# Decoder layer: self-attention, masked cross-attention, top-2 mixture of experts

A Trainium2 kernel in raw Bass, and a series of changes to it. Each change is traced through the code, then its result is given.

The kernel takes 64 batches in 16 groups of four and pipelines self-attention, cross-attention with a null key, and top-2 routing across the groups. The sync engine loads and stores, the tensor engine multiplies and transposes into PSUM, the scalar engine empties PSUM and takes exponentials, the vector engine does masks, residuals and routing, and GPSIMD does the reciprocal square roots, several of the high and low splits and the scatter of routed rows. A second phase runs 40 tiles of 512 routed rows through eight experts, two experts per `expert_pair`, and a last phase combines the rows per token. Engines are ordered by counted semaphores, and steps that depend on each other within the vector or GPSIMD queue are ordered by `Chain.link`, which waits for each linked instruction to complete, by a wait on a semaphore that the earlier step raises, or by a wait on a semaphore that another engine raises behind such a wait.

## The inputs

The reference program's inputs, by name, type and shape:

~~~text
x: float32 [64, 128, 128]
ctx_768: float32 [64, 120, 96]
mask_BxS2_bf1: bool [64, 120]
L0_attn_Wq: float32 [128, 128]
L0_attn_Wk: float32 [128, 128]
L0_attn_Wv: float32 [128, 128]
L0_xattn_g_norm: float32 [128]
L0_xattn_null_kv: float32 [2, 64]
L0_xattn_Wq: float32 [128, 1024]
L0_xattn_Wkv: float32 [96, 2048]
L0_xattn_Wout: float32 [1024, 128]
L0_xattn_g_out: float32 [128]
L0_ffn_Wg: float32 [8, 128]
L0_ffn_W1: float32 [8, 128, 512]
L0_ffn_W2: float32 [8, 256, 128]
~~~

## The kernel

This version passes the check below. Parts that the changes do not touch are left out, as marked.

~~~python
from contextlib import ExitStack
import concourse.bass as bass
from concourse import mybir
F32 = mybir.dt.float32
F32R = mybir.dt.float32r
BF16 = mybir.dt.bfloat16
I32 = mybir.dt.int32
U8 = mybir.dt.uint8
ALU = mybir.AluOpType
ACT = mybir.ActivationFunctionType
AX_X = mybir.AxisListType.X
B, T, D = 64, 128, 128
S2, C = 120, 96
H, E = 16, 64
KEYS = S2 + 1
CA = C + 2
NULL_ROW, MASK_ROW = C, C + 1
GB = 4
NG = B // GB
HH = H // 2
HB = HH // 2
X, K2, FI = 8, 2, 256
TOKENS = B * T
CAP = int(TOKENS * K2 * 1.25 / X)
SLOTS = X * CAP
SG = 512
GPX = CAP // SG
MASKED = -float(2 ** 100)
SKIP = float(2 * SLOTS)
EPS = 1e-5
BANK = 512
assert CAP % SG == 0 and GPX % 2 == 1
class Chain:
    def __init__(self, eng, sem):
        self.eng, self.sem, self.n, self.loop = eng, sem, 0, None
    def enter(self, i, start, per):
        self.loop = (i, start, per, self.n)
    def leave(self, turns):
        i, start, per, n0 = self.loop
        assert self.n - n0 == per, (self.n - n0, per)
        self.n, self.loop = n0 + per * turns, None
    def link(self, ins):
        ins.then_inc(self.sem, 1)
        self.n += 1
        if self.loop is None:
            self.eng.wait_ge(self.sem, self.n)
        else:
            i, start, per, _ = self.loop
            self.eng.wait_ge(self.sem, i * per + (self.n - start * per))
def wait(eng, sem, value):
    if not isinstance(value, int) or value > 0:
        eng.wait_ge(sem, value)
def decoder(nc, x, ctx_in, mask, wq_s, wk_s, wv_s, g_norm, null_kv, wq_c, wkv, wout, g_out, wg, w1, w2, out):
    with ExitStack() as stack:
        def sb(name, shape, dt=F32):
            return stack.enter_context(nc.sbuf_tensor(name, shape, dt))
        def pair(name):
            return stack.enter_context(nc.psum_tensor(name, [128, 2, BANK], F32))
        def sem(name):
            return stack.enter_context(nc.semaphore(name))
        xs_d = nc.dram_tensor("routed_rows", [SLOTS, D], F32, kind="Internal").ap()
        ys_d = nc.dram_tensor("expert_rows", [SLOTS, D], F32, kind="Internal").ap()
        x2_d = nc.dram_tensor("tokens_x2", [TOKENS, D], F32, kind="Internal").ap()
# ... lines 64 to 106 left out
        A = [sb(f"A{i}", [CA, H, T]) for i in range(2)]
        V = [sb(f"V{i}", [KEYS, H, E + 1]) for i in range(2)]
        top = sb("top", [T, 2, HB])
        shifted = [sb(f"shifted{i}", [T, 2, HB, KEYS]) for i in range(2)]
        P = [sb(f"P{i}", [T, H, KEYS]) for i in range(2)]
        PT = sb("PT", [KEYS, HH, T])
        rec = sb("rec", [T, 2, HB])
        O = sb("O", [T, H, E])
        OT = sb("OT", [128, 8, T])
# ... lines 116 to 145 left out
        with ExitStack() as early:
            def eb(name, shape, dt=F32):
                return early.enter_context(nc.sbuf_tensor(name, shape, dt))
# ... lines 149 to 174 left out
        def live(g, k):
            if not isinstance(g, int):
                return True, True, True, True
            c = GB * g + k
            return c < B, 1 <= c <= B, 2 <= c < B + 2, c + 1 < B
        def more(g):
            return not isinstance(g, int) or g + 1 < NG
        def routes(g):
            return not isinstance(g, int) or 1 <= g <= NG
        def all_groups(eng, group, chain=None, links=0):
            group(0)
            group(1)
# ... lines 187 to 194 left out
        def alone(eng):
            eng.sem_inc(s["waited"], 1)
        def heads4(ps, rows, width):
            return ps[:rows, :, 0:HB * width].rearrange("p b (h e) -> p b h e", h=HB)
        @block.sync
        def _(sp):
            sp.dma_start(x_raw[:], x[0:GB].rearrange("b t d -> t b d")).then_inc(s["x_in"], 16)
            for dst, src in ((wq_a[:], wq_s), (wk_a[:], wk_s), (wv_self[:], wv_s), (wq_sb[:], wq_c),
# ... lines 203 to 205 left out
                             (w2_all[:], w2.rearrange("e (i p) d -> p e i d", p=128))):
                sp.dma_start(dst, src).then_inc(s["weights_in"], 16)
            sp.wait_ge(s["zero_set"], 1)
            sp.dma_start(ctx_rows[0:S2, :, 0:C], ctx_in[0:GB].rearrange("b j c -> j b c")).then_inc(s["ctx_in"], 16)
            for dst, kv in ((wk_aug, 0), (wv_aug, 1)):
                sp.dma_start(dst[NULL_ROW:NULL_ROW + 1, :].rearrange("o (h e) -> o h e", h=H),
                             null_kv[kv:kv + 1, :].unsqueeze(1).broadcast_to([1, H, E])).then_inc(s["small_in"], 16)
            sp.dma_start(g_col[:], g_norm.rearrange("(d o) -> d o", o=1)).then_inc(s["small_in"], 16)
            sp.dma_start(g_out_bc[:], g_out.rearrange("(o d) -> o d", o=1).broadcast_to([T, D])).then_inc(s["small_in"], 16)
            sp.dma_start(wg_sb[:], wg).then_inc(s["small_in"], 16)
            sp.dma_start(mask_u8[:], mask).then_inc(s["mask_in"], 16)
            rows = 2048 * 128 // D
            for z in range(SLOTS // rows):
                sp.dma_start(xs_d[z * rows:(z + 1) * rows].rearrange("(p r) d -> p (r d)", p=128), zeros[:]).then_inc(s["xs_zeroed"], 16)
            sp.wait_ge(s["r1_done"], 1)
            sp.dma_start(x_raw[:], x[GB:2 * GB].rearrange("b t d -> t b d")).then_inc(s["x_in"], 16)
            def group(g):
                def batches(dram, i):
                    part = dram[i * GB:(i + 1) * GB] if isinstance(i, int) else dram[bass.ds(i * GB, GB)]
                    return part.rearrange("b j c -> j b c")
                if more(g):
                    sp.wait_ge(s["ctxT_done"], g + 1)
                    sp.dma_start(ctx_rows[0:S2, :, 0:C], batches(ctx_in, g + 1)).then_inc(s["ctx_in"], 16)
                if routes(g):
                    sp.wait_ge(s["x2_done"], g)
                    at_row = (g - 1) * (GB * T)
                    rows2 = x2_d[at_row:at_row + GB * T] if isinstance(g, int) else x2_d[bass.ds(at_row, GB * T)]
                    sp.dma_start(rows2.rearrange("(b t) d -> t b d", t=T), x2[:]).then_inc(s["x2_saved"], 16)
                if not isinstance(g, int) or g + 2 < NG:
                    sp.wait_ge(s["r1_done"], g + 2)
                    sp.dma_start(x_raw[:], batches(x, g + 2)).then_inc(s["x_in"], 16)
# ... lines 237 to 242 left out
            group(NG)
            sp.wait_ge(s["scattered"], 16 * 2 * GB * NG)
            def rows_of(dram, t):
                part = dram[t * SG:(t + 1) * SG] if isinstance(t, int) else dram[bass.ds(t * SG, SG)]
                return part.rearrange("(p r) d -> p r d", p=128)
            def expert_pair(i):
                for u in range(2 * GPX):
                    t = 2 * GPX * i + u
                    if not isinstance(t, int) or t >= 2:
                        sp.wait_ge(s["xgT_done"], t - 1)
                    sp.dma_start(xg[u % 2][:], rows_of(xs_d, t)).then_inc(s[f"xg_in{u % 2}"], 16)
                    if not isinstance(t, int) or t >= 2:
                        sp.wait_ge(s["y_kept"], t - 1)
                        sp.dma_start(rows_of(ys_d, t - 2), yg[u % 2][:]).then_inc(s[f"yg_out{u % 2}"], 16)
# ... lines 257 to 259 left out
            for t in (X * GPX - 2, X * GPX - 1):
                sp.wait_ge(s["y_kept"], t + 1)
                sp.dma_start(rows_of(ys_d, t), yg[t % 2][:]).then_inc(s[f"yg_out{t % 2}"], 16)
            sp.wait_ge(s["x2_saved"], 16 * NG)
            def tokens_of(dram, t):
                part = dram[t * GB * T:(t + 1) * GB * T] if isinstance(t, int) else dram[bass.ds(t * (GB * T), GB * T)]
                return part.rearrange("(b t) d -> t b d", t=T)
# ... lines 267 to 280 left out
            for u in range(2):
                sp.wait_ge(s[f"out_saved{u}"], 16 * NG // 2)
                sp.wait_ge(s[f"yg_out{u}"], 16 * X * GPX // 2)
        @block.gpsimd
        def _(pool):
# ... lines 286 to 293 left out
            chain.link(pool.memset(neg_half[:], -0.5))
            pool.memset(taken[:], 0.0).then_inc(s["zero_set"], 1)
            for t in (ident, causal, row_bias):
                chain.link(pool.memset(t[:], 0.0))
# ... lines 298 to 311 left out
            pool.memset(top[:], 0.0).then_inc(s["consts"], 1)
            def rsqrt(dst, var, plus):
                alone(pool)
                chain.link(pool.tensor_scalar(plus, var, EPS, None, ALU.add))
                return pool.tensor_tensor(dst, plus, neg_half[:, 0:dst.shape[1]], ALU.pow)
            def self_norm(g):
                pool.wait_ge(s["r1_var"], g + 1)
                var = mv1[:, :, 1]
                chain.link(rsqrt(rs1[:], var, lnt[:, 0, :]))
                chain.link(pool.tensor_tensor(lnt[:, 1, :], rs1[:], rs1[:], ALU.mult))
                chain.link(pool.tensor_tensor(lnt[:, 2, :], lnt[:, 1, :], var, ALU.mult))
                rsqrt(rn1[:, 1, :], lnt[:, 2, :], lnt[:, 0, :]).then_inc(s["x1_rstd"], 1)
            def split(hi, lo, whole, done):
                alone(pool)
                chain.link(pool.tensor_copy(hi, whole))
                alone(pool)
                pool.tensor_tensor(lo, whole, hi.bitcast(F32), ALU.subtract).then_inc(done, 1)
            def split_x1T(g):
                pool.wait_ge(s["x1T_kept"], g + 1)
                split(x1T_hi[:], x1T_lo[:], x1T[:], s["x1T_split"])
            def split_ctxT(g):
                pool.wait_ge(s["ctxT_kept"], g + 1)
                split(ctxT_hi[:], ctxT_lo[:], ctxT[:], s["ctxT_split"])
            split_ctxT(0)
            self_norm(0)
            split_x1T(0)
            pool.wait_ge(s["xs_zeroed"], 16 * (SLOTS // 2048))
            def group(g):
                for k in range(GB):
                    c, p, q, n = live(g, k)
                    if q:
                        pool.wait_ge(s["out_var"], GB * g + (k - 1))
                        rsqrt(rs_o[:], mv_o[:, 1:2], lne_o[:]).then_inc(s["out_rstd"], 1)
                    if k == 0 and (not isinstance(g, int) or g >= 2):
                        pool.wait_ge(s["slots_done"], g - 1)
                        alone(pool)
                        for b in range(GB):
                            for j in range(2):
                                pool.indirect_dma_start(
                                    out=xs_d, out_offset=bass.IndirectOffsetOnAxis(ap=slot[:, j, b:b + 1], axis=0),
                                    in_=x2[:, b, :], in_offset=None, bounds_check=SLOTS - 1,
                                    oob_is_err=False).then_inc(s["scattered"], 16)
                    if k == 1 and routes(g):
                        pool.wait_ge(s["r2_var"], g)
                        rsqrt(rs2[:], mv2[:, :, 1], lne2[:]).then_inc(s["x2_rstd"], 1)
                    if k == 1 and (not isinstance(g, int) or g < NG):
                        pool.wait_ge(s["r2_done"], GB * g) if routes(g) else None
                        alone(pool)
                        pool.tensor_copy(x1_late[:], x1[:, 1:GB, :]).then_inc(s["x1_saved"], 1)
                    if k == 2 and more(g):
                        self_norm(g + 1)
                    if k == 2 and more(g):
                        split_x1T(g + 1)
                    if k == 3 and more(g):
                        split_ctxT(g + 1)
            all_groups(pool, group, chain, POOL_LINKS)
            pool.wait_ge(s["slots_done"], NG)
            for b in range(GB):
                for j in range(2):
                    pool.indirect_dma_start(
                        out=xs_d, out_offset=bass.IndirectOffsetOnAxis(ap=slot[:, j, b:b + 1], axis=0),
                        in_=x2[:, b, :], in_offset=None, bounds_check=SLOTS - 1,
                        oob_is_err=False).then_inc(s["scattered"], 16)
            def expert_pair(i):
                for u in range(2):
                    e = 2 * i + u
                    if not isinstance(e, int) or e >= 2:
                        pool.wait_ge(s["y_done"], GPX * e - GPX)
                    one = (lambda t: t[:, e]) if isinstance(e, int) else (lambda t: t[:, bass.ds(e, 1)])
                    whole = one(w1_all) if isinstance(e, int) else one(w1_all).rearrange("p o f -> p (o f)")
                    down = one(w2_all) if isinstance(e, int) else one(w2_all).rearrange("p o i d -> p (o i) d")
                    alone(pool)
                    chain.link(pool.tensor_copy(w2_e[u][:], down))
                    split(w1_hi[u][:], w1_lo[u][:], whole, s["w_split"])
# ... lines 386 to 390 left out
            for u in range(2):
                pool.wait_ge(s[f"yg_out{u}"], 16 * X * GPX // 2)
            def token_pair(i):
                for u in range(2):
# ... lines 395 to 411 left out
        def _(act):
            def copy(dst, src, **kw):
                return nc.scalar.activation(dst, src, ACT.Copy, **kw)
            act.wait_ge(s["setup_T"], 1)
            copy(wqT_a[:], ps_s[:, 0, 0:128])
            copy(wkT_a[:], ps_s[:, 0, 128:256])
            copy(wgT[:], ps_s[:, 0, 256:256 + X]).then_inc(s["setup_Ts"], 1)
            act.wait_ge(s["setup_T"], 2)
            copy(wqT[:].rearrange("p j d -> p (j d)"), ps_0[:].rearrange("p b n -> p (b n)")).then_inc(s["setup_Ts"], 1)
            act.wait_ge(s["setup_T"], 3)
            copy(wkT[:].rearrange("p (b j) c -> p b j c", b=2), heads4(ps_1, 128, CA)).then_inc(s["setup_Ts"], 1)
            def self_xT(g):
                act.wait_ge(s["xT_done"], g + 1)
                copy(xT[:].rearrange("p b t -> p (b t)"), ps_t[:, 0, :]).then_inc(s["xT_kept"], 1)
            def self_AV(g):
                act.wait_ge(s["sA_done"], g + 1)
                copy(sA[:].rearrange("p b t -> p (b t)"), ps_t[:, 0, :]).then_inc(s["sA_kept"], 1)
                act.wait_ge(s["sV_done"], g + 1)
                copy(sV[:].rearrange("p b t -> p (b t)"), ps_t[:, 1, :]).then_inc(s["sV_kept"], 1)
            def self_exp(g):
                act.wait_ge(s["sS_masked"], g + 1)
                for b in range(GB):
                    last = nc.scalar.activation(sP[:, b, :], sS[:, b, :], ACT.Exp, bias=s_nmax[:, b:b + 1],
                                                accum_out=s_sum[:, b:b + 1])
                last.then_inc(s["sP_done"], 1)
            def self_PT(g):
                act.wait_ge(s["sPT_done"], g + 1)
                copy(sPT[:].rearrange("p b t -> p (b t)"), ps_t[:, 1, :]).then_inc(s["sPT_kept"], 1)
            def turn_x1(g):
                act.wait_ge(s["x1T_done"], g + 1)
                copy(x1T[:].rearrange("p b t -> p (b t)"), ps_t[:, 0, :]).then_inc(s["x1T_kept"], 1)
            def turn_ctx(g):
                act.wait_ge(s["ctxT_done"], g + 1)
                copy(ctxT[:].rearrange("p b j -> p (b j)"), ps_t[:CA, 0, 0:GB * KEYS]).then_inc(s["ctxT_kept"], 1)
            def keep_A(n, par, half):
                act.wait_ge(s["a_done"], n * 2 + (half + 1))
                nc.scalar.activation(A[par][:, HH * half:HH * (half + 1), :].rearrange("p h t -> p (h t)"),
                                     ps_0[:CA].rearrange("p b n -> p (b n)"), ACT.Identity,
                                     bias=row_bias[:, 0:1]).then_inc(s["a_kept"], 1)
# ... lines 451 to 458 left out
            def exp_half(cnt, k, half):
                act.wait_ge(s["shifted_done"], cnt + (half + 1))
                nc.scalar.activation(P[k % 2][:, HH * half:HH * (half + 1), :].rearrange("p h j -> p (h j)"),
                                     shifted[half][:].rearrange("p b h j -> p (b h j)"), ACT.Exp,
                                     scale=(rn1[:, 0, k:k + 1])).then_inc(s["probs_done"], 1)
            def keep_PT(cnt, half):
                act.wait_ge(s["PT_done"], cnt + (half - 1))
                copy(PT[:].rearrange("p h t -> p (h t)"), ps_t[:KEYS].rearrange("p b n -> p (b n)")).then_inc(s["PT_kept"], 1)
            def group(g):
                for k in range(GB):
                    c, p, q, n = live(g, k)
                    cnt = 2 * GB * g + 2 * k
                    if k == 0 and c:
                        act.wait_ge(s["x1_rstd"], g + 1)
                        if p:
                            act.wait_ge(s["probs_done"], cnt)
                        copy(rn1[:, 0, :], rn1[:, 1, :]).then_inc(s["act_chain"], 1)
                        act.wait_ge(s["act_chain"], g + 1)
                    if c:
                        act.wait_ge(s["v_done"], GB * g + (k + 1))
                        copy(V[k % 2][:, :, 0:E], ps_1[:KEYS].rearrange("p b (h e) -> p (b h) e", e=E)).then_inc(s["v_kept"], 1)
                    if p:
                        keep_PT(cnt, 0)
                    if c:
                        exp_half(cnt, k, 0)
                    if n:
                        keep_A(GB * g + (k + 1), (k + 1) % 2, 0)
                    if k == 0 and more(g):
                        self_xT(g + 1)
                    if k == 1 and more(g):
                        self_exp(g + 1)
                    if k == 2 and routes(g):
                        act.wait_ge(s["x2T_done"], g)
                        copy(x2T[:].rearrange("p b t -> p (b t)"), ps_t[:, 1, :]).then_inc(s["x2T_kept"], 1)
                    if k == 3 and routes(g):
                        act.wait_ge(s["dlt_done"], g)
                        nc.scalar.activation(ex[:], dlt[:], ACT.Exp).then_inc(s["ex_done"], 1)
                    if p:
                        keep_PT(cnt, 1)
                    if n:
                        keep_A(GB * g + (k + 1), (k + 1) % 2, 1)
                    if k == 0 and more(g):
                        self_AV(g + 1)
                    if k == 1 and more(g):
                        self_PT(g + 1)
                    if k == 2 and more(g):
                        turn_x1(g + 1)
                    if k == 3 and more(g):
                        turn_ctx(g + 1)
                    if p:
                        act.wait_ge(s["OT_done"], GB * g + k)
                        copy(OT[:].rearrange("p j t -> p (j t)"), ps_1[:].rearrange("p b n -> p (b n)")).then_inc(s["OT_kept"], 1)
                    if c:
                        exp_half(cnt, k, 1)
            all_groups(act, group)
            def rows_hi(t):
                act.wait_ge(s["xgT_done"], t + 1)
                copy(xgT_hi[:], ps_t[:, 0, :]).then_inc(s["xg_hi_kept"], 1)
            def expert_pair(i):
                for u in range(2 * GPX):
                    t = 2 * GPX * i + u
                    rows_hi(t)
                    act.wait_ge(s["inp_done"], t + 1)
                    if not isinstance(t, int) or t >= 1:
                        act.wait_ge(s["hid_done"], t)
                    nc.scalar.activation(act_u[:], ps_0[:], ACT.Gelu).then_inc(s["gelu_done"], 1)
                    if not isinstance(t, int) or t >= 1:
                        keep_y(t - 1, (u - 1) % 2)
            def keep_y(t, par):
                act.wait_ge(s["y_done"], t + 1)
                if not isinstance(t, int) or t >= 2:
                    act.wait_ge(s[f"yg_out{par}"], store_count(t - 2, par))
                copy(yg[par][:].rearrange("p r d -> p (r d)"), ps_s[:, 0, :]).then_inc(s["y_kept"], 1)
            def store_count(t, par):
                return t * 8 + (16 - 8 * par)
            expert_pair(0)
            with act.Fori(1, X // 2) as i:
                expert_pair(i)
            keep_y(X * GPX - 1, 1)
        @block.vector
        def _(dve):
            chain = Chain(dve, s["dve_chain"])
            v = nc.vector
            dve.wait_ge(s["mask_in"], 16)
            chain.link(v.tensor_copy(mask_f[:], mask_u8[:]))
            v.tensor_scalar(mask_f[:], mask_f[:], 1.0, -MASKED, ALU.subtract, ALU.mult).then_inc(s["setup_mask"], 1)
            dve.wait_ge(s["setup_qk"], 1)
            v.tensor_scalar(wqk[:], ps_s[:, 1, 0:D], float(D) ** -0.5, None, ALU.mult).then_inc(s["setup_done"], 1)
            dve.wait_ge(s["setup_T"], 4)
            chain.link(v.tensor_copy(maskT[:], ps_s[:S2, 1, 128:128 + B]))
            def mask_col(g):
                src = maskT[:, GB * g:GB * (g + 1)] if isinstance(g, int) else maskT[:, bass.ds(g * GB, GB)]
                v.tensor_scalar(ctx_rows[0:S2, :, MASK_ROW], src, 1.0, None, ALU.mult).then_inc(s["mask_col"], 1)
            dve.wait_ge(s["zero_set"], 1)
            mask_col(0)
            dve.wait_ge(s["small_in"], 16 * 5)
            dve.wait_ge(s["weights_in"], 16 * 9)
            for half in range(2):
                dve.wait_ge(s["setup_G"], half + 1)
                ps = ps_0 if half == 0 else ps_1
                whole = zeros[:, 0:HH * CA].rearrange("p (i b c) -> p b i c", b=2, c=CA)
                if half == 0:
                    dve.wait_ge(s["xs_zeroed"], 16 * (SLOTS // 2048))
                chain.link(v.tensor_scalar(whole, heads4(ps, D, CA), g_col[:, 0:1], float(E) ** -0.5, ALU.mult, ALU.mult))
                flat = zeros[:, 0:HH * CA]
                hi = G_hi[:, HH * half:HH * (half + 1), :].rearrange("p h c -> p (h c)")
                lo = G_lo[:, HH * half:HH * (half + 1), :].rearrange("p h c -> p (h c)")
                chain.link(v.tensor_copy(hi, flat))
                chain.link(v.tensor_tensor(lo, flat, hi.bitcast(F32), ALU.subtract))
            chain.link(v.tensor_copy(wv_hi[:], wv_aug[:]))
            v.tensor_tensor(wv_lo[:], wv_aug[:], wv_hi[:].bitcast(F32), ALU.subtract).then_inc(s["setup_Gs"], 1)
            def self_mask(g):
                dve.wait_ge(s["sS_done"], g + 1)
                chain.link(v.tensor_tensor(sS[:], ps_t[:, 0, :].rearrange("p (b t) -> p b t", b=GB),
                                           causal[:].unsqueeze(1).broadcast_to([T, GB, T]), ALU.add))
                v.tensor_reduce(s_nmax[:], sS[:], AX_X, ALU.max, negate=True).then_inc(s["sS_masked"], 1)
            def self_residual(g):
                dve.wait_ge(s["sPV_done"], g + 1)
                dve.wait_ge(s["x_in"], g * 16 + 16)
                chain.link(v.reciprocal(s_rec[:], s_sum[:]))
                for b in range(GB):
                    last = v.scalar_tensor_tensor(r1[:, b, :], ps_t[:, 0, T * b:T * (b + 1)], s_rec[:, b:b + 1],
                                                  x_raw[:, b, :], ALU.mult, ALU.add)
                last.then_inc(s["r1_done"], 1)
                dve.wait_ge(s["r1_done"], g + 1)
# ... lines 584 to 590 left out
            def self_apply(g):
                dve.wait_ge(s["x1_rstd"], g + 1)
                for b in range(GB):
                    last = v.tensor_scalar(x1[:, b, :], r1[:, b, :], mv1[:, b, 0:1], rs1[:, b:b + 1],
                                           ALU.subtract, ALU.mult)
                last.then_inc(s["x1_done"], 1)
# ... lines 597 to 607 left out
            def scale_heads(cnt, half):
# ... lines 609 to 611 left out
                dst = O[:, HH * half:HH * (half + 1), :].rearrange("p (b h) e -> p b h e", b=2)
                v.tensor_tensor(dst, heads[:, :, :, 0:E], rec[:].unsqueeze(3).broadcast_to([T, 2, HB, E]),
                                ALU.mult).then_inc(s["heads_scaled"], 1)
            def route_top2(g):
                dve.wait_ge(s["logits_done"], g)
                L = ps_t[:, 1, 0:GB * X].rearrange("p (b e) -> p b e", b=GB)
                revs = rev[:].unsqueeze(1).broadcast_to([T, GB, X])
                for j in range(2):
                    src = L if j == 0 else L2[:]
                    chain.link(v.tensor_reduce(m12[:, j, :], src, AX_X, ALU.max))
                    chain.link(v.tensor_tensor(eq[:], src, m12[:, j, :].unsqueeze(2).broadcast_to([T, GB, X]), ALU.is_equal))
                    chain.link(v.tensor_tensor(eq[:], eq[:], revs, ALU.mult))
                    chain.link(v.tensor_reduce(r12[:, j, :], eq[:], AX_X, ALU.max))
                    chain.link(v.tensor_tensor(oh[:, j], r12[:, j, :].unsqueeze(2).broadcast_to([T, GB, X]), revs, ALU.is_equal))
                    if j == 0:
                        v.scalar_tensor_tensor(L2[:], oh[:, 0], MASKED, L, ALU.mult, ALU.add).then_inc(s["logits_read"], 1)
                        dve.wait_ge(s["logits_read"], g)
                v.tensor_tensor(picked[:], oh[:, 0], oh[:, 1], ALU.add).then_inc(s["picked_done"], 1)
                v.tensor_tensor(dlt[:], m12[:, 1, :], m12[:, 0, :], ALU.subtract).then_inc(s["dlt_done"], 1)
            def route_ranks(g):
                dve.wait_ge(s["rank_done"], g)
                ranks = ps_t[:, 1, 0:(GB + 1) * X].rearrange("p (b e) -> p b e", e=X)
                chain.link(v.tensor_tensor(pos[:], ranks[:, 0:GB, :], taken[:].unsqueeze(1).broadcast_to([T, GB, X]), ALU.add))
                v.tensor_tensor(taken[:], taken[:], ranks[:, GB, :], ALU.add).then_inc(s["rank_read"], 1)
            def route_slots(g):
                dve.wait_ge(s["ex_done"], g)
                dve.wait_ge(s["rank_read"], g)
                chain.link(v.tensor_scalar(gate[:, 0, :], ex[:], 1.0, None, ALU.add))
                chain.link(v.tensor_tensor(at[:], oh[:], pos[:].unsqueeze(1).broadcast_to([T, 2, GB, X]), ALU.mult))
                chain.link(v.reciprocal(gate[:, 0, :], gate[:, 0, :]))
                chain.link(v.tensor_reduce(place[:], at[:], AX_X, ALU.add))
                chain.link(v.tensor_tensor(gate[:, 1, :], ex[:], gate[:, 0, :], ALU.mult))
                v.tensor_scalar(first[:], r12[:], -float(CAP), float(X * CAP), ALU.mult, ALU.add)
                chain.link(v.tensor_scalar(over[:], place[:], float(CAP), None, ALU.is_ge))
                chain.link(v.tensor_tensor(slot_f[:], first[:], place[:], ALU.add))
                v.scalar_tensor_tensor(slot[:], over[:], SKIP, slot_f[:], ALU.mult, ALU.add).then_inc(s["slots_done"], 1)
                dst = (lambda t: t[:, g - 1, :].rearrange("p (j b) -> p j b", j=2)) if isinstance(g, int) else \
                    (lambda t: t[:, bass.ds(g - 1, 1), :].rearrange("p o (j b) -> p (o j) b", j=2))
                chain.link(v.scalar_tensor_tensor(dst(back_all), place[:], float(CAP - 1), first[:], ALU.min, ALU.add))
                chain.link(v.tensor_scalar(over[:], over[:], -1.0, 1.0, ALU.mult, ALU.add))
                chain.link(v.tensor_tensor(dst(gate_all), over[:], gate[:], ALU.mult))
            def group(g):
                for k in range(GB):
                    c, p, q, n = live(g, k)
                    cnt = 2 * GB * g + 2 * k
                    if c:
                        shift(c, cnt, 0, p)
                    if k == 3 and routes(g):
                        route_top2(g)
                    if q:
                        dve.wait_ge(s["wout_done"], GB * g + (k - 1))
                        chain.link(v.bn_stats(st_o[:], ps_0[:, 0, 0:D]))
                        alone(dve)
                        v.bn_aggr(mv_o[:], st_o[:]).then_inc(s["out_var"], 1)
                        dve.wait_ge(s["out_var"], GB * g + (k - 1))
                        v.scalar_tensor_tensor(centred[:], ps_0[:, 0, 0:D], mv_o[:, 0:1], g_out_bc[:], ALU.subtract,
                                               ALU.mult).then_inc(s["out_centred"], 1)
                    if p:
                        scale_heads(cnt, 0)
                    if q:
                        dve.wait_ge(s["out_rstd"], GB * g + (k - 1))
                        dve.wait_ge(s["out_centred"], GB * g + (k - 1))
                        if k == 3:
                            dve.wait_ge(s["x1_saved"], g + 1)
                        res = x1[:, 0, :] if k == 2 else x1_of(g, k)
                        j = (k + 2) % GB
                        v.scalar_tensor_tensor(r2[:, j, :], centred[:], rs_o[:, 0:1], res, ALU.mult,
                                               ALU.add).then_inc(s["r2_done"], 1)
                        dve.wait_ge(s["r2_done"], GB * g + (k - 1))
                        chain.link(v.bn_stats(st_o[:], r2[:, j, :]))
                        alone(dve)
                        last = v.bn_aggr(mv2[:, j, :], st_o[:])
                        if k == 1:
                            last.then_inc(s["r2_var"], 1)
                        else:
                            chain.link(last)
                    if k == 1 and more(g):
                        self_mask(g + 1)
                    if k == 2 and more(g):
                        self_residual(g + 1)
                    if k == 3 and routes(g):
# ... lines 693 to 700 left out
                    if k == 1 and routes(g):
# ... lines 702 to 708 left out
                        last.then_inc(s["x2_done"], 1)
                    if k == 2 and more(g):
                        dve.wait_ge(s["x1_saved"], g + 1)
                        self_apply(g + 1)
                    if k == 3 and routes(g):
                        route_slots(g)
            def x1_of(g, k):
                return x1_late[:, {3: 0, 0: 1, 1: 2}[k], :]
            all_groups(dve, group, chain, DVE_LINKS)
            def rows_lo(t):
                dve.wait_ge(s["xg_hi_kept"], t + 1)
                v.tensor_tensor(xgT_lo[:], ps_t[:, 0, :], xgT_hi[:].bitcast(F32), ALU.subtract).then_inc(s["xg_lo_kept"], 1)
            def expert_pair(i):
                for u in range(2 * GPX):
                    t = 2 * GPX * i + u
                    rows_lo(t)
                    dve.wait_ge(s["gates_done"], t + 1)
                    dve.wait_ge(s["gelu_done"], t + 1)
                    v.tensor_tensor(hid[u % 2][:], act_u[:], ps_1[:], ALU.mult).then_inc(s["hid_done"], 1)
            expert_pair(0)
            with dve.Fori(1, X // 2) as i:
                expert_pair(i)
            def set_idx(t, u):
                src = (lambda a: a[:, t, :]) if isinstance(t, int) else (lambda a: a[:, bass.ds(t, 1), :].rearrange("p o n -> p (o n)"))
                if not isinstance(t, int) or t >= 2:
                    dve.wait_ge(s[f"y_back{u}"], back_count(t - 2, u))
                v.tensor_scalar(idx[u][:], src(back_all), 1.0, None, ALU.mult).then_inc(s["idx_set"], 1)
            def back_count(t, u):
                return t * (8 * GB * 2) + (16 * 2 * GB - 8 * GB * 2 * u)
            set_idx(0, 0)
            def token_pair(i):
                for u in range(2):
                    t = 2 * i + u
                    if not (isinstance(t, int) and t + 1 >= NG):
                        set_idx(t + 1, (u + 1) % 2)
                    gates = gate_all[:, t, :] if isinstance(t, int) else gate_all[:, bass.ds(t, 1), :].rearrange("p o n -> p (o n)")
                    chain.link(v.tensor_scalar(gate_t[:], gates, 1.0, None, ALU.mult))
                    dve.wait_ge(s[f"y_back{u}"], back_count(t, u))
                    dve.wait_ge(s[f"x2_back{u}"], t * 8 + (16 - 8 * u))
                    for j in range(2):
                        for b in range(GB):
                            last = v.scalar_tensor_tensor(r3[:, b, :], yb[u][:, j, b, :], gate_t[:, j * GB + b:j * GB + b + 1],
                                                          (x2b[u] if j == 0 else r3)[:, b, :], ALU.mult, ALU.add)
                        chain.link(last)
                    for b in range(GB):
# ... lines 754 to 773 left out
        def _(pe):
            mm = nc.tensor.matmul
            def turn(dst, src):
                rows = src.shape[0]
                return nc.tensor.transpose(dst, src, ident[:rows, :rows])
            def mm3(dst, a, b):
                mm(dst, a[0], b[0], start=True, stop=False)
                mm(dst, a[1], b[0], start=False, stop=False)
                return mm(dst, a[0], b[1], start=False, stop=True)
            pe.wait_ge(s["consts"], 1)
            pe.wait_ge(s["weights_in"], 16 * 9)
            pe.wait_ge(s["small_in"], 16 * 5)
            turn(ps_s[:, 0, 0:128], wq_a[:])
# ... lines 787 to 808 left out
            def self_xT(g):
                pe.wait_ge(s["x_in"], g * 16 + 16)
                for b in range(GB):
                    last = turn(ps_t[:, 0, T * b:T * (b + 1)], x_raw[:, b, :])
                last.then_inc(s["xT_done"], 1)
            def self_AV(g):
                pe.wait_ge(s["xT_kept"], g + 1)
                mm(ps_t[:, 0, :], wqk[:], xT[:].rearrange("p b t -> p (b t)"), start=True, stop=True).then_inc(s["sA_done"], 1)
                for b in range(GB):
                    last = mm(ps_t[:, 1, T * b:T * (b + 1)], xT[:, b, :], wv_self[:], start=True, stop=True)
                last.then_inc(s["sV_done"], 1)
            def self_S(g):
                pe.wait_ge(s["sA_kept"], g + 1)
                for b in range(GB):
                    last = mm(ps_t[:, 0, T * b:T * (b + 1)], sA[:, b, :], xT[:, b, :], start=True, stop=True)
                last.then_inc(s["sS_done"], 1)
            def self_PT(g):
                pe.wait_ge(s["sP_done"], g + 1)
                for b in range(GB):
                    last = turn(ps_t[:, 1, T * b:T * (b + 1)], sP[:, b, :])
                last.then_inc(s["sPT_done"], 1)
            def self_PV(g):
                pe.wait_ge(s["sPT_kept"], g + 1)
                pe.wait_ge(s["sV_kept"], g + 1)
                for b in range(GB):
                    last = mm(ps_t[:, 0, T * b:T * (b + 1)], sPT[:, b, :], sV[:, b, :], start=True, stop=True)
                last.then_inc(s["sPV_done"], 1)
            def turn_x1(g):
                pe.wait_ge(s["x1_done"], g + 1)
                for b in range(GB):
                    last = turn(ps_t[:, 0, T * b:T * (b + 1)], x1[:, b, :])
                last.then_inc(s["x1T_done"], 1)
            def turn_ctx(g):
                pe.wait_ge(s["ctx_in"], g * 16 + 16)
                pe.wait_ge(s["mask_col"], g + 1)
                for b in range(GB):
                    last = turn(ps_t[:CA, 0, KEYS * b:KEYS * (b + 1)], ctx_rows[:, b, :])
                last.then_inc(s["ctxT_done"], 1)
            def project(n, k, half):
                for i in range(HH):
                    h = HH * half + i
                    last = mm3(ps_0[:CA, i // HB, T * (i % HB):T * (i % HB + 1)], (G_hi[:, h, :], G_lo[:, h, :]),
                               (x1T_hi[:, k, :], x1T_lo[:, k, :]))
                last.then_inc(s["a_done"], 1)
# ... lines 853 to 869 left out
            def scores(k, half):
                for i in range(HH):
                    h = HH * half + i
                    last = mm(ps_s[:, i // HB, KEYS * (i % HB):KEYS * (i % HB + 1)], A[k % 2][:, h, :], ctxT[:, k, :],
                              start=True, stop=True)
                last.then_inc(s["scores_done"], 1)
            def turn_probs(k, half):
                for i in range(HH):
                    last = turn(ps_t[:KEYS, i // HB, T * (i % HB):T * (i % HB + 1)], P[k % 2][:, HH * half + i, :])
                last.then_inc(s["PT_done"], 1)
            def weigh(k, half):
                for i in range(HH):
                    last = mm(ps_1[:, i // HB, (E + 1) * (i % HB):(E + 1) * (i % HB + 1)], PT[:, i, :],
                              V[k % 2][:, HH * half + i, :], start=True, stop=True)
                last.then_inc(s["pv_done"], 1)
            def group(g):
                for k in range(GB):
# ... lines 887 to 907 left out
                    if k == 0:
                        pe.wait_ge(s["ctxT_kept"], g + 1) if more(g - 1) else None
                        if routes(g - 1):
                            pe.wait_ge(s["rank_read"], g - 1)
# ... lines 912 to 1021 left out
            def down(t, u):
                e = u // GPX
                pe.wait_ge(s["hid_done"], t + 1)
                if not isinstance(t, int) or t >= 1:
                    pe.wait_ge(s["y_kept"], t)
                for r in range(4):
                    for j in range(2):
                        last = mm(ps_s[:, 0, D * r:D * (r + 1)], hid[u % 2][:, j, 128 * r:128 * (r + 1)], w2_e[e][:, j, :],
                                  start=(j == 0), stop=(j == 1))
                last.then_inc(s["y_done"], 1)
            def expert_pair(i):
                for u in range(2 * GPX):
                    t = 2 * GPX * i + u
                    turn_rows(t, u)
                    if u % GPX == 0:
                        pe.wait_ge(s["w_split"], 2 * i + (u // GPX + 1))
                    up(t, u)
                    if not isinstance(t, int) or t >= 1:
                        down(t - 1, (u - 1) % (2 * GPX))
            expert_pair(0)
            with pe.Fori(1, X // 2) as i:
                expert_pair(i)
            down(X * GPX - 1, 2 * GPX - 1)
POOL_LINKS = 12
DVE_LINKS = 51
_INS = ["x", "ctx_768", "mask_BxS2_bf1", "L0_attn_Wq", "L0_attn_Wk", "L0_attn_Wv", "L0_xattn_g_norm",
        "L0_xattn_null_kv", "L0_xattn_Wq", "L0_xattn_Wkv", "L0_xattn_Wout", "L0_xattn_g_out",
        "L0_ffn_Wg", "L0_ffn_W1", "L0_ffn_W2"]
def kernel(**inputs):
    import numpy as _np
    import concourse.bacc as _bacc
    from concourse import mybir as _mybir
    from concourse.bass_utils import run_bass_kernel_spmd as _run
    nc = _bacc.Bacc("TRN2", target_bir_lowering=False, num_devices=1)
    arrays, args = {}, []
    for name in _INS:
        a = _np.ascontiguousarray(inputs[name])
        arrays[f"in_{name}_dram"] = a
        args.append(nc.dram_tensor(f"in_{name}_dram", a.shape, _mybir.dt.from_np(a.dtype), kind="ExternalInput").ap())
    args.append(nc.dram_tensor("out_0_dram", (B, T, D), F32, kind="ExternalOutput").ap())
# ... lines 1062 to 1065 left out
~~~

## The check

Each version is built for the chip and then run in the instruction-level simulator with its race detector on. The run must end, and the outputs must be finite and agree with the reference within bounds. A version can fail by a data race (a PSUM bank conflict among them), a semaphore race, a deadlock, NaN or inf, wrong values, a read of memory that it has not written, or a refusal by the build. The simulator fills memory that was never written with NaN and refuses most reads of bytes that still belong to an earlier tile.

## Change 1, to the kernel above

~~~diff
--- before.py
+++ after.py
@@ -354,7 +354,7 @@
                     if k == 1 and routes(g):
                         pool.wait_ge(s["r2_var"], g)
                         rsqrt(rs2[:], mv2[:, :, 1], lne2[:]).then_inc(s["x2_rstd"], 1)
-                    if k == 1 and (not isinstance(g, int) or g < NG):
+                    if k == 1 and more(g):
                         pool.wait_ge(s["r2_done"], GB * g) if routes(g) else None
                         alone(pool)
                         pool.tensor_copy(x1_late[:], x1[:, 1:GB, :]).then_inc(s["x1_saved"], 1)
@@ -672,7 +672,7 @@
                         dve.wait_ge(s["out_rstd"], GB * g + (k - 1))
                         dve.wait_ge(s["out_centred"], GB * g + (k - 1))
                         if k == 3:
-                            dve.wait_ge(s["x1_saved"], g + 1)
+                            dve.wait_ge(s["x1_saved"], g + 1) if more(g) else None
                         res = x1[:, 0, :] if k == 2 else x1_of(g, k)
                         j = (k + 2) % GB
                         v.scalar_tensor_tensor(r2[:, j, :], centred[:], rs_o[:, 0:1], res, ALU.mult,
~~~

The GPSIMD copy of `x1` into `x1_late`, and the vector engine's `k == 3` wait on `x1_saved`, now take place only where `more(g)` is true. Two things are to be checked: whether `x1_late` holds the right group's rows at every read through `x1_of`, and whether every value of `x1_saved` that is still waited for is reached.

At `k == 1` of group g, GPSIMD copies `x1[:, 1:GB, :]` into `x1_late`. `x1_of` reads slice 0 at `k == 3` of group g, then slices 1 and 2 at k = 0 and k = 1 of group g + 1. NG is 16, so `more(15)` tests 16 < 16 and is false, as it must be to stop `self_norm(g + 1)` after the last group. Group 15 therefore makes no copy, and `x1_late` keeps group 14's rows, batches 57, 58 and 59. The residuals of batch 61 (group 15, k = 3) and of batches 62 and 63 (group 16, where `live` still sets q for c = 64 and 65) are taken from those rows.

`x1_saved` now receives 15 increments, from groups 0 to 14. Its two waits, at `k == 3` and before `self_apply(g + 1)`, both stand under `more(g)`, so the highest value asked for is 15. Every wait is met.

Nothing parks and `x1_late` holds written, ordered data, so the program finishes with three batches of `r2` built on the wrong residual.

Verdict: it gives wrong values.

Result: the version gave wrong values.

~~~text
output 0 (64, 128, 128): relative error 2.841e-01 (under 2e-2 is asked for); farthest at (61, 31, 60): -2.3044917583465576 for 3.573348045349121
~~~

## Change 2, to the kernel above

~~~diff
--- before.py
+++ after.py
@@ -556,11 +556,9 @@
             for half in range(2):
                 dve.wait_ge(s["setup_G"], half + 1)
                 ps = ps_0 if half == 0 else ps_1
-                whole = zeros[:, 0:HH * CA].rearrange("p (i b c) -> p b i c", b=2, c=CA)
-                if half == 0:
-                    dve.wait_ge(s["xs_zeroed"], 16 * (SLOTS // 2048))
+                flat = shifted[0][:].rearrange("p b h j -> p (b h j)")[:, 0:HH * CA]
+                whole = flat.rearrange("p (i b c) -> p b i c", b=2, c=CA)
                 chain.link(v.tensor_scalar(whole, heads4(ps, D, CA), g_col[:, 0:1], float(E) ** -0.5, ALU.mult, ALU.mult))
-                flat = zeros[:, 0:HH * CA]
                 hi = G_hi[:, HH * half:HH * (half + 1), :].rearrange("p h c -> p (h c)")
                 lo = G_lo[:, HH * half:HH * (half + 1), :].rearrange("p h c -> p (h c)")
                 chain.link(v.tensor_copy(hi, flat))
@@ -721,13 +719,16 @@
             def expert_pair(i):
                 for u in range(2 * GPX):
                     t = 2 * GPX * i + u
-                    rows_lo(t)
                     dve.wait_ge(s["gates_done"], t + 1)
                     dve.wait_ge(s["gelu_done"], t + 1)
                     v.tensor_tensor(hid[u % 2][:], act_u[:], ps_1[:], ALU.mult).then_inc(s["hid_done"], 1)
+                    if not (isinstance(t, int) and t + 1 == X * GPX):
+                        rows_lo(t + 1)
+            rows_lo(0)
             expert_pair(0)
-            with dve.Fori(1, X // 2) as i:
+            with dve.Fori(1, X // 2 - 1) as i:
                 expert_pair(i)
+            expert_pair(X // 2 - 1)
             def set_idx(t, u):
                 src = (lambda a: a[:, t, :]) if isinstance(t, int) else (lambda a: a[:, bass.ds(t, 1), :].rearrange("p o n -> p (o n)"))
                 if not isinstance(t, int) or t >= 2:
~~~

The setup stages G in `shifted[0]` instead of `zeros` without the vector engine's wait on `xs_zeroed`, and `rows_lo(t + 1)` now follows tile t's `hid` product, with the first call and last pair outside the loop. Two things are to be checked: whether `shifted[0]` is large enough and free until `G_lo` is written, and whether `rows_lo` runs exactly once per tile, in an order the other engines can meet.

`shifted[0]` has shape [T, 2, HB, KEYS], which is 2 * 4 * 121 = 968 floats per partition, and the staging takes HH * CA = 8 * 98 = 784 on all 128. The vector engine writes `whole`, copies it to `hi` and subtracts into `lo`, each under `chain.link`, so the second half and every later vector instruction follow the completed read of `flat`. The scalar engine's read in `exp_half` waits for `shifted_done`, which belongs to the groups after setup. `zeros` is no longer overwritten here, so the DMAs counted by `xs_zeroed` need no protection from this code, and GPSIMD keeps its own wait for them before scattering.

There are 2 * GPX = 10 tiles per pair. Pair 0 issues `rows_lo` for tiles 1 to 10, the loop with i = 1 and 2 for 11 to 30, and pair 3 for 31 to 39, where t + 1 = 40 is skipped. With `rows_lo(0)` in front, each tile has one call. The queue reads `rows_lo(t)`, `hid` of t, `rows_lo(t + 1)`, the same order as before the change. The latter waits for `rows_hi(t + 1)`, behind Gelu of t and `keep_y(t - 1)`, which need nothing from the vector queue later than `hid` of t - 1 and `rows_lo(t)`. No circle forms.

Verdict: it passes the check.

Result: the version passed the check.

## Change 3, to the kernel above

~~~diff
--- before.py
+++ after.py
@@ -672,7 +672,7 @@
                         dve.wait_ge(s["out_rstd"], GB * g + (k - 1))
                         dve.wait_ge(s["out_centred"], GB * g + (k - 1))
                         if k == 3:
-                            dve.wait_ge(s["x1_saved"], g + 1)
+                            dve.wait_ge(s["x1_saved"], g + 1) if more(g) else None
                         res = x1[:, 0, :] if k == 2 else x1_of(g, k)
                         j = (k + 2) % GB
                         v.scalar_tensor_tensor(r2[:, j, :], centred[:], rs_o[:, 0:1], res, ALU.mult,
~~~

The vector engine's wait on `x1_saved` at `k == 3` is now issued only where `more(g)` is true, while the GPSIMD copy into `x1_late` is unchanged. Two things are to be checked: whether the last group's copy into `x1_late` is ordered before its reads through `x1_of` by another wait such as `out_rstd`, and whether `self_apply` overwrites `x1` only after the copy has read it.

The wait is dropped only at g = 15, where `more(15)` tests 16 < 16. There GPSIMD issues the copy into `x1_late` at k = 1 and `rsqrt(rs_o[:], ...)` at k = 2 and k = 3. `out_rstd` gains one increment per such call, and the vector engine at k = 3 waits for 4 * 15 + 2 = 62, which only the k = 3 call supplies. The Trainium skill's "GPSIMD Engine Reference" states that a core begins an instruction after finishing its share of the one before, and that completion needs all eight cores. Count 62 therefore implies a finished copy, and the reads in group 16 stand behind the same wait.

`self_apply(g + 1)` keeps its own `dve.wait_ge(s["x1_saved"], g + 1)` under `k == 2 and more(g)`. Its final call, for group 15, runs in group 14 behind a count of 15. Nothing writes `x1` after that, and group 15's copy waits for `r2_done` at 60, which the vector engine signals after that call. Sixteen copies are still made and the highest count awaited is 15, so every wait is met.

Verdict: it passes the check.

Result: the version passed the check.
